# A change to a kernel

A Trainium2 kernel in raw Bass for eight cores. Each change is traced through the code before it is run; then its result is given, and at the end why.

## The inputs

From the reference program:

~~~python
kernel_name = 'mk_seq_postln_d1_jaxref_1024_d87385'
def setup_inputs(seed: int = 0):
    np.random.seed(seed)
    _w = jnp.asarray
    def _L0_attn_setup():
        import jax, jax.numpy as jnp
        import numpy as np
        SEQ_LEN = 2048
        DIM_EMB = 1024
        DIM_K = 1024
        DIM_V = 1024
        BATCH = 4
        key = jax.random.key(seed)
        kx, kq, kk, kv, ko = jax.random.split(key, 5)
        s = DIM_EMB ** (-0.5)
        return {'x': jax.random.normal(kx, (BATCH, SEQ_LEN, DIM_EMB), dtype=jnp.float32), 'Wq': jax.random.normal(kq, (DIM_EMB, DIM_K), dtype=jnp.float32) * s, 'Wk': jax.random.normal(kk, (DIM_EMB, DIM_K), dtype=jnp.float32) * s, 'Wv': jax.random.normal(kv, (DIM_EMB, DIM_V), dtype=jnp.float32) * s, 'Wo': jax.random.normal(ko, (DIM_V, DIM_V), dtype=jnp.float32) * DIM_V ** (-0.5)}
    _L0_attn_in = _L0_attn_setup()
    def _L0_ffn_setup():
        import jax, jax.numpy as jnp
        import numpy as np
        DIM = 1024
        HIDDEN = 3072
        SCALE = 1.0 / 127.0
        def _dequant(w_int, dtype):
            return w_int.astype(dtype) * jnp.asarray(SCALE, dtype)
        key = jax.random.key(seed)
        k_x, k_g, k_u, k_d = jax.random.split(key, 4)
        x = jax.random.normal(k_x, (4, 2048, DIM), dtype=jnp.float32)
        w_gate = jax.random.randint(k_g, (HIDDEN, DIM), -127, 128, dtype=jnp.int32)
        w_up = jax.random.randint(k_u, (HIDDEN, DIM), -127, 128, dtype=jnp.int32)
        w_down = jax.random.randint(k_d, (DIM, HIDDEN), -127, 128, dtype=jnp.int32)
        return {'x': x, 'w_gate': w_gate, 'w_up': w_up, 'w_down': w_down}
    _L0_ffn_in = _L0_ffn_setup()
    _d = {
        "L0_attn_x": _L0_attn_in["x"],
        "L0_attn_Wq": _L0_attn_in["Wq"],
        "L0_attn_Wk": _L0_attn_in["Wk"],
        "L0_attn_Wv": _L0_attn_in["Wv"],
        "L0_attn_Wo": _L0_attn_in["Wo"],
        "L0_ffn_w_gate": _L0_ffn_in["w_gate"],
        "L0_ffn_w_up": _L0_ffn_in["w_up"],
        "L0_ffn_w_down": _L0_ffn_in["w_down"],
    }
    _x0 = _d["L0_attn_x"]
    _d["L0_attn_x"] = jax.random.normal(jax.random.fold_in(jax.random.key(seed), 1), (16, 2048, 1024), dtype=_x0.dtype)
    del _x0
    return _d
~~~

## The kernel

This version passes the check below. Parts that the changes do not touch are left out, as marked.

~~~python
import numpy as np
import concourse.bass as bass
import concourse.mybir as mybir
from concourse.bass_utils import run_bass_kernel_spmd
F32 = mybir.dt.float32
BF16 = mybir.dt.bfloat16
I32 = mybir.dt.int32
AF = mybir.ActivationFunctionType
ALU = mybir.AluOpType
AX = mybir.AxisListType
P = 128
S = 2048
D = 1024
H = 3072
NT = S // P
ND = D // P
NH = H // P
NG = NT // 4
SEQ_PER_CORE = 2
N_CORES = 8
NU = SEQ_PER_CORE * NT
NB = SEQ_PER_CORE * NG
INV_SQRT_DK = 1.0 / 32.0
DEQ = 1.0 / 127.0
EPS = 1e-5
KB = 1024
NXR = 3
NXT = 6
NV = 18
NE = 3
LAG = 2
NTP = 4
NHP = NH // 2
NBLK = NU // 2
ITS = ([(hp, tp) for tp0 in (0, 2) for hp in (0, 1) for tp in (tp0, tp0 + 1)]
       + [(hp, tp) for hp in range(2, NHP) for tp in range(NTP)])
NIT = len(ITS)
G_MM = 14
G_DVE = 12
G_ACT = 6
D_MM = 7
D_DVE = 8
LEAD = 10
def q_index(G, m):
    return m if G == 0 else step_index(4 * (G - 1) + m // 2) + m % 2
def step_index(u):
    return 8 + 4 * min(u, NU - 4) + 2 * max(u - (NU - 4), 0)
def v_index(u, h):
    return step_index(u) + (2 if u < NU - 4 else 0) + h
def build_program():
    nc = bass.Bass("TRN2", target_bir_lowering=False)
    x_d = nc.dram_tensor("x", [SEQ_PER_CORE, S, D], F32, kind="ExternalInput")
    xt_d = nc.dram_tensor("xt", [SEQ_PER_CORE, NG, P, ND, 512], F32, kind="ExternalInput")
    wqt_d = nc.dram_tensor("wqt", [2, 4, P, 2, 512], F32, kind="ExternalInput")
    wkt_d = nc.dram_tensor("wkt", [2, 4, P, 2, 512], F32, kind="ExternalInput")
    wvt_d = nc.dram_tensor("wvt", [2, 4, P, 2, 512], F32, kind="ExternalInput")
    wo_d = nc.dram_tensor("wo", [2, 4, P, 2, 512], F32, kind="ExternalInput")
    wgu_d = nc.dram_tensor("wgu", [NH, P, 2, ND, P], I32, kind="ExternalInput")
    wdt_d = nc.dram_tensor("wdt", [12, P, 4, 512], I32, kind="ExternalInput")
    out_d = nc.dram_tensor("out", [SEQ_PER_CORE, S, D], F32, kind="ExternalOutput")
    y_dram = nc.dram_tensor("ydram", [SEQ_PER_CORE * S, D], F32, kind="Internal")
    ybf_dram = nc.dram_tensor("ybf", [SEQ_PER_CORE * S, D], BF16, kind="Internal")
    wdx_dram = nc.dram_tensor("wdx", [12, P, 7, 512], BF16, kind="Internal")
    h_dram = nc.dram_tensor("hdram", [NBLK, P, NH, 256], BF16, kind="Internal")
    PS = nc.alloc_psum_tensor("PS", [P, 4096], F32)
    avail = nc.sbuf_bytes_remaining - 1024
    backing = nc.alloc_sbuf_tensor("backing", [P, avail], mybir.dt.uint8)
    base = nc.lookup_mloc(backing).addr
    def at(name, off, shape, dtype):
        return nc.alloc_sbuf_tensor_at(name, list(shape), dtype, offset=base + off)
    def bank(k, width=512):
        return PS[:, k * 512:k * 512 + width]
    identb = at("identb", 0, [P, P], BF16)
# ... lines 74 to 76 left out
    ri = at("ri", 576, [P, 4], F32)
    mhalf = at("mhalf", 608, [P, 1], F32)
    stats = at("stats", 640, [P, 2, 2, 6], F32)
    mv = at("mv", 736, [P, 2, 2], F32)
    ve = at("ve", 768, [P, 2], F32)
    rstd = at("rstd", 800, [P, 2], F32)
    shift = at("shift", 832, [P, 2], F32)
    xr = [at(f"xr{i}", 2 * KB + 4 * KB * i, [P, D], F32) for i in range(NXR)]
    R = 14 * KB
    A = at("A", R, [P, ND, D], BF16)
    B = at("B", R + 16 * KB, [P, ND, D], BF16)
    wq = [at(f"wq{i}", R + 32 * KB + 8 * KB * i, [P, ND, 512], BF16) for i in range(2)]
    wk = [at(f"wk{i}", R + 130 * KB + 8 * KB * i, [P, ND, 512], BF16) for i in range(2)]
    wv = [at(f"wv{i}", R + 96 * KB + 8 * KB * i, [P, ND, 512], BF16) for i in range(2)]
    wo = [at(f"wo{i}", R + 112 * KB + 8 * KB * i, [P, ND, 512], BF16) for i in range(2)]
    xT = [at(f"xT{i}", R + 48 * KB + 8 * KB * i, [P, ND, 512], BF16) for i in range(NXT)]
    qT = [at(f"qT{i}", R + 32 * KB + 8 * KB * i, [P, ND, 512], BF16) for i in range(2)]
    V = [at(f"v{i}", R + (96 + 2 * i) * KB, [P, D], BF16) for i in range(NV)]
    E = [at(f"E{i}", o * KB, [P, S], BF16) for i, o in enumerate((146, 150, 154))]
    ET = [at(f"ET{i}", o * KB, [P, NT, P], BF16) for i, o in enumerate((158, 162, 166))]
    WA = [at(f"wa{i}", (14 + 14 * i) * KB, [P, 2, ND, P], BF16) for i in range(2)]
    WB = [at(f"wb{i}", (18 + 14 * i) * KB, [P, 2, ND, P], BF16) for i in range(2)]
    WS = [[at(f"ws{i}{j}", (22 + 14 * i + 2 * j) * KB, [P, 2, 4, P], BF16) for j in range(3)] for i in range(2)]
    ra = [at(f"ra{i}", o * KB, [P, ND, 512], BF16) for i, o in enumerate((170, 78, 198, 94))]
    rb = [at(f"rb{i}", o * KB, [P, ND, 512], BF16) for i, o in enumerate((178, 86, 102, 122))]
    ys = [[at(f"ys{i}{j}", o * KB, [P, 4, 512], BF16) for j, o in enumerate(of)]
          for i, of in enumerate(((186, 190, 194), (46, 50, 138), (110, 114, 118), (130, 134, 142)))]
    tmp = [at(f"tmp{i}", o * KB, [P, 512], F32) for i, o in enumerate([42, 44, 158, 160, *range(54, 70, 2)])]
    Tg, Cg, Tu, Cu, s12, s21 = [tmp[2 * i:2 * i + 2] for i in range(6)]
    wst = at("wst", 70 * KB, [P, 7, 512], BF16)
    hst = [at(f"hst{i}", o * KB, [P, 4, 2, 256], BF16) for i, o in enumerate((146, 154, 166))]
    def wd_comp(name, of):
        return [at(f"{name}{i}", o * KB, [P, 4, 512], BF16) for i, o in enumerate(of)]
    wd12 = wd_comp("wd12", (14, 18, 22))
    wd21 = wd_comp("wd21", (150, 162, 170))
    wds0 = wd_comp("wds0", (174, 178, 182))
    wd22 = wd_comp("wd22", (186, 190, 194))
    wd11 = wd_comp("wd11", (46, 50, 78))
    wds21 = wd_comp("wds21", (82, 86, 90))
    wds12 = wd_comp("wds12", (138, 102, 106))
    wd_all = (wd12, wd21, wds0, wd22, wd11, wds21, wds12)
    wd_place = (1, 2, 6, 3, 0, 5, 4)
    hb = [at(f"hb{i}", o * KB, [P, NH, 256], BF16) for i, o in enumerate((110, 122, 54))]
    hs = [[at(f"hs{i}{j}", o * KB, [P, 12, P], BF16) for j, o in enumerate(of)]
          for i, of in enumerate(((198, 201, 10), (134, 142, 146), (66, 69, 72)))]
    dT = [at(f"dT{i}", (42 + 2 * i) * KB, [P, 512], F32) for i in range(2)]
    xd = [at(f"xd{i}", o * KB, [P, D], F32) for i, o in enumerate((2, 6, 28, 32))]
    def sem(name):
        return nc.alloc_semaphore(name=name)
    wq_in = [[sem(f"wq_in{a}{i}") for i in range(4)] for a in range(2)]
    wk_in = [[sem(f"wk_in{a}{i}") for i in range(4)] for a in range(2)]
    wv_in = [[sem(f"wv_in{a}{i}") for i in range(4)] for a in range(2)]
    wo_in = [[sem(f"wo_in{a}{i}") for i in range(4)] for a in range(2)]
    xt_in = [sem(f"xt_in{i}") for i in range(NXT)]
    w_in = [sem(f"w_in{i}") for i in range(2)]
    wd_in = [sem(f"wd_in{i}") for i in range(7)]
    wst_in = sem("wst_in")
    wst_out = sem("wst_out")
    xr_in = [sem(f"xr_in{i}") for i in range(NXR)]
    yt_in = [sem(f"yt_in{i}") for i in range(NTP)]
    xd_in = [sem(f"xd_in{i}") for i in range(4)]
    hb_in = [sem(f"hb_in{i}") for i in range(3)]
# ... lines 139 to 147 left out
    pe_gu = sem("pe_gu")
    pe_dn = sem("pe_dn")
    act_wp = sem("act_wp")
    act_proj = sem("act_proj")
    act_exp = sem("act_exp")
    act_g = sem("act_g")
    act_d = sem("act_d")
    act_nrm = sem("act_nrm")
    dve_wp = sem("dve_wp")
    dve_nmax = sem("dve_nmax")
    dve_ri = sem("dve_ri")
    dve_res = sem("dve_res")
    dve_d = sem("dve_d")
    dve_st = sem("dve_st")
    dve_mv = sem("dve_mv")
    dve_nrm = sem("dve_nrm")
    dve_g = sem("dve_g")
    dve_w = sem("dve_w")
    dve_ws = sem("dve_ws")
    dve_yc = sem("dve_yc")
    dve_hs = sem("dve_hs")
    pool_const = sem("pool_const")
    pool_w = sem("pool_w")
    pool_yc = sem("pool_yc")
    pool_shift = sem("pool_shift")
    pool_ve = sem("pool_ve")
    pool_rstd = sem("pool_rstd")
    def y_stores(u):
        return 16 * (u // NXR + 1)
    def h_stores(it, sl):
        return 16 * ((it - sl) // 3 + 1)
    def pe_program(e):
        for p in range(2):
            lw, rw = (wq, wk) if p == 0 else (wv, wo)
            l_in, r_in = (wq_in, wk_in) if p == 0 else (wv_in, wo_in)
            for quad in range(4):
                a, b = divmod(quad, 2)
                first = (4 * p + quad) % 2 * 4
                for kc in range(ND):
# ... lines 187 to 189 left out
                    for i in range(4):
                        if kc == 0 and 4 * p + quad >= 2:
                            done = 2 * (4 * p + quad - 2) + i // 2 + 1
                            e.wait_ge(dve_wp if i % 2 else act_wp, done)
                        mm = e.matmul(bank(first + i), lw[a][:, kc, i * P:(i + 1) * P], rw[b][:, kc, :],
                                      start=kc == 0, stop=kc == ND - 1)
# ... lines 196 to 210 left out
        def project_v(u):
            c = (u % 4) * P
            for h in range(2):
                n = v_index(u, h)
                e.wait_ge(act_proj, n - 1)
                for dc in range(ND):
                    mm = e.matmul(bank(4 + (n + 1) % 2), xT[(u // 4) % NXT][:, dc, c:c + P],
                                  B[:, dc, h * 512:(h + 1) * 512], start=dc == 0, stop=dc == ND - 1)
                mm.then_inc(pe_proj, 1)
        def scores(u):
            s, t = divmod(u, NT)
            g, j = divmod(t, 4)
            q = qT[(u // 4) % 2]
            e.wait_ge(act_proj, q_index(u // 4, ND - 1) + 1)
            if u == 0:
                e.wait_ge(pool_const, 2)
            else:
                e.wait_ge(act_exp, u)
            for c in range(g + 1):
                w = 512 if c < g else (j + 1) * P
                for dc in range(ND):
                    mm = e.matmul(bank(c, w), q[:, dc, j * P:(j + 1) * P], xT[(4 * s + c) % NXT][:, dc, 0:w],
                                  start=dc == 0, stop=dc == ND - 1)
                    if c == g and dc == 0:
                        e.matmul(PS[:, c * 512 + j * P:c * 512 + (j + 1) * P], identb[:], maskb[:],
                                 start=False, stop=False)
            mm.then_inc(pe_sc, 1)
        def attend(u):
            s, t = divmod(u, NT)
            e.wait_ge(et_in[u % NE], 16 * (u // NE + 1))
            e.wait_ge(act_proj, v_index(u, 1) + 1)
            if u > 0:
                e.wait_ge(dve_res, u)
            for h in range(2):
                for k in range(t + 1):
                    mm = e.matmul(bank(6 + h), ET[u % NE][:, k, :], V[(s * NT + k) % NV][:, h * 512:(h + 1) * 512],
                                  start=k == 0, stop=k == t)
            mm.then_inc(pe_att, 1)
        for m in range(ND):
            project_q(0, m)
        for u in range(NU):
            if u // 4 + 1 < NB:
# ... lines 253 to 256 left out
            if u >= LAG:
                attend(u - LAG)
        for u in range(NU - LAG, NU):
            attend(u)
        def gate_up(it):
            hp, tp = ITS[it]
            b = hp % 2
            bk = [bank((6 * it + j) % 8) for j in range(6)]
            gp, gq, up, uq, gr, ur = bk
            M = it * G_DVE
            def product(out, w, y, start):
                for dc in range(4):
                    mm = e.matmul(out, w[:, dc, :], y[:, dc, :], start=start and dc == 0, stop=dc == 3,
                                  skip_group_check=not start)
                mm.then_inc(pe_gu, 1)
            def w_ready(n):
                if tp == 0 and hp < 2:
                    e.wait_ge(pool_w, 5 * hp + n)
                elif tp == 0:
                    e.wait_ge(dve_w, 5 * (hp - 2) + n)
            if tp == 0:
                e.wait_ge(w_in[b], 32 * (hp // 2 + 1))
            if hp == 0:
                if tp < 2:
                    e.wait_ge(dve_yc, tp + 1)
                else:
                    e.wait_ge(pool_yc, tp - 1)
            if it == 0:
                e.wait_ge(act_exp, NU)
                e.wait_ge(act_proj, v_index(NU - 1, 1) + 1)
            if it == 1:
                e.wait_ge(dve_res, NU)
            if it >= 2:
                e.wait_ge(dve_g, M - 2 * G_DVE + 10)
# ... lines 291 to 294 left out
            if it >= 1:
                e.wait_ge(dve_g, M - G_DVE + 7)
            product(up, WA[b][:, 1, 0:4], rb[tp][:, 0:4], True)
            if it >= 1:
                e.wait_ge(dve_g, M - G_DVE + 8)
            product(uq, WB[b][:, 1, 4:8], ra[tp][:, 4:8], True)
            if it >= 1:
                e.wait_ge(dve_g, M - G_DVE + 9)
            w_ready(1)
            product(gr, WS[b][0][:, 0], ys[tp][0], True)
            if it >= 1:
                e.wait_ge(dve_g, M - G_DVE + 11)
            product(ur, WS[b][0][:, 1], ys[tp][0], True)
# ... lines 308 to 327 left out
        def down(blk):
            p, q, r = [bank(3 * (blk % 2) + j) for j in range(3)]
            h, (h0, h1, h2) = hb[blk % 3], hs[blk % 3]
            M = blk * D_DVE
            def product(out, a, w, start):
                for hc in range(12):
                    if blk == 0 and hc % 4 == 0:
                        e.wait_ge(wd_in[wd_all.index(w)], 16 * (hc // 4 + 1))
                    mm = e.matmul(out, a[:, hc, :], w[hc // 4][:, hc % 4, :],
                                  start=start and hc == 0, stop=hc == 11,
                                  skip_group_check=not start)
                mm.then_inc(pe_dn, 1)
            e.wait_ge(hb_in[blk % 3], 16 * (blk // 3 + 1))
            if blk == 0:
                e.wait_ge(dve_g, (NIT - 2) * G_DVE + 10)
            elif blk == 1:
                e.wait_ge(dve_g, (NIT - 1) * G_DVE + 11)
            else:
                e.wait_ge(dve_d, M - 2 * D_DVE + 7)
            product(p, h[:, 0:12, 0:P], wd12, True)
            if blk == 0:
                e.wait_ge(dve_g, (NIT - 2) * G_DVE + 12)
            elif blk >= 2:
                e.wait_ge(dve_d, M - 2 * D_DVE + 8)
            product(q, h[:, 12:24, P:256], wd21, True)
            if blk == 0:
                e.wait_ge(dve_g, (NIT - 1) * G_DVE + 7)
            e.wait_ge(dve_hs, 5 * blk + 1)
            product(r, h0, wds0, True)
            e.wait_ge(act_d, blk + 1)
            e.wait_ge(dve_hs, 5 * blk + 2)
            product(p, h1, wd22, False)
            e.wait_ge(dve_d, M + 1)
            e.wait_ge(dve_hs, 5 * blk + 3)
            product(q, h2, wd11, False)
            e.wait_ge(dve_d, M + 5)
            e.wait_ge(dve_hs, 5 * blk + 4)
            product(p, h[:, 12:24, 0:P], wds21, False)
            e.wait_ge(dve_d, M + 6)
            e.wait_ge(dve_hs, 5 * blk + 5)
            product(q, h[:, 0:12, P:256], wds12, False)
        for it in range(NIT):
# ... lines 370 to 372 left out
    def act_program(e):
# ... lines 374 to 382 left out
        def evict(n, dst):
            e.wait_ge(pe_proj, n + 1)
            e.copy(dst, bank(4 + (n + 1) % 2)).then_inc(act_proj, 1)
        for m in range(ND):
            evict(q_index(0, m), qT[0][:, m, :])
        for u in range(NU):
            G = u // 4 + 1
# ... lines 390 to 401 left out
        for it in range(NIT):
            k = it % 2
            gp, gq, up, uq, gr, ur = [bank((6 * it + j) % 8) for j in range(6)]
            M = it * G_MM
            e.wait_ge(pe_gu, M + 1)
            e.copy(Tg[k][:], gp).then_inc(act_g, 1)
            e.wait_ge(pe_gu, M + 3)
            if it >= 2:
                e.wait_ge(dve_g, (it - 1) * G_DVE)
            e.copy(Tu[k][:], up).then_inc(act_g, 1)
            e.wait_ge(pe_gu, M + 7)
            e.activation(s12[k][:], gp, AF.Silu, scale=DEQ).then_inc(act_g, 1)
            e.wait_ge(pe_gu, M + 8)
            e.activation(s21[k][:], gq, AF.Silu, scale=DEQ).then_inc(act_g, 1)
            e.wait_ge(dve_g, it * G_DVE + 7)
            e.activation(gr, Cg[k][:], AF.Silu, scale=DEQ).then_inc(act_g, 1)
            e.wait_ge(dve_g, it * G_DVE + 8)
            e.activation(ur, Tg[k][:], AF.Silu, scale=DEQ).then_inc(act_g, 1)
        for blk in range(NBLK):
            e.wait_ge(pe_dn, blk * D_MM + 1)
            if blk >= 2:
                e.wait_ge(dve_d, (blk - 2) * D_DVE + 4)
            e.copy(dT[blk % 2][:], bank(3 * (blk % 2))).then_inc(act_d, 1)
            for v in (2 * blk, 2 * blk + 1):
                r = xd[v % 4]
                e.wait_ge(pool_shift, v + 1)
                e.activation(r[:], r[:], AF.Identity, bias=shift[:, v % 2:v % 2 + 1],
                             scale=rstd[:, v % 2:v % 2 + 1]).then_inc(act_nrm, 1)
    def dve_program(e):
        for p in range(2):
            dst = A if p == 0 else B
            for quad in range(4):
                a, b = divmod(quad, 2)
                for i in (1, 3):
                    k = 4 * (4 * p + quad) + i
                    e.wait_ge(pe_wp, k + 1)
                    e.tensor_scalar_mul(dst[:, a * 4 + i, b * 512:(b + 1) * 512], bank(k % 8),
                                        INV_SQRT_DK if p == 0 else 1.0).then_inc(dve_wp, 1)
        def row_stats(r, sl, h):
            return e.bn_stats(stats[:, sl, h, :], r[:, h * 512:(h + 1) * 512])
        def normalise(r, L):
            sl = L % 2
            e.wait_ge(dve_st, L + 1)
            if L >= 2:
                e.wait_ge(pool_ve, L - 1)
            e.bn_aggr(mv[:, sl, :], stats[:, sl, :, :].rearrange("p a c -> p (a c)")).then_inc(dve_mv, 1)
            e.wait_ge(pool_rstd, L + 1)
            e.tensor_scalar(r[:], r[:], mv[:, sl, 0:1], rstd[:, sl:sl + 1],
                            ALU.subtract, ALU.mult).then_inc(dve_nrm, 1)
        def attended(u):
            r = xr[u % NXR]
            q4 = u % 4
            e.wait_ge(act_exp, u + 1)
            e.reciprocal(ri[:, q4:q4 + 1], rs[:, q4:q4 + 1]).then_inc(dve_ri, 1)
            e.wait_ge(pe_att, u + 1)
            e.wait_ge(dve_ri, u + 1)
            e.wait_ge(xr_in[u % NXR], 16 * (u // NXR + 1))
            e.scalar_tensor_tensor(r[:], PS[:, 3072:4096], ri[:, q4:q4 + 1], r[:],
                                   ALU.mult, ALU.add).then_inc(dve_res, 1)
            e.wait_ge(dve_res, u + 1)
            row_stats(r, u % 2, 0)
            row_stats(r, u % 2, 1).then_inc(dve_st, 1)
            normalise(r, u)
        def y_sum(tp, op):
# ... lines 466 to 491 left out
        def gate_up(it):
            k = it % 2
            gp, gq, up, uq, gr, ur = [bank((6 * it + j) % 8) for j in range(6)]
            M = it * G_MM
            A0 = it * G_ACT
            M0 = it * G_DVE
            h = hst[it % 3]
            def two(ap):
                return ap.rearrange("p (a b) -> p a b", a=2)
            e.wait_ge(pe_gu, M + 2)
            e.wait_ge(act_g, A0 + 1)
            e.tensor_tensor(Tg[k][:], gq, Tg[k][:], ALU.add).then_inc(dve_g, 1)
            e.wait_ge(pe_gu, M + 4)
            e.wait_ge(act_g, A0 + 2)
            e.tensor_tensor(Tu[k][:], uq, Tu[k][:], ALU.add).then_inc(dve_g, 1)
            e.wait_ge(pe_gu, M + 5)
            e.wait_ge(dve_g, M0 + 1)
            e.tensor_tensor(Tg[k][:], gr, Tg[k][:], ALU.add).then_inc(dve_g, 1)
            e.wait_ge(pe_gu, M + 6)
            e.wait_ge(dve_g, M0 + 2)
            e.tensor_tensor(Tu[k][:], ur, Tu[k][:], ALU.add).then_inc(dve_g, 1)
            e.wait_ge(pe_gu, M + 9)
            e.wait_ge(act_g, A0 + 3)
            if it >= 3:
                e.wait_ge(h_out[it % 3], h_stores(it - 3, it % 3))
            e.tensor_tensor(h[:, 2:4, 0, :], two(up), two(s12[k][:]), ALU.mult).then_inc(dve_g, 1)
            e.wait_ge(pe_gu, M + 10)
            e.wait_ge(act_g, A0 + 4)
            e.tensor_tensor(h[:, 0:2, 1, :], two(uq), two(s21[k][:]), ALU.mult).then_inc(dve_g, 1)
            e.wait_ge(pe_gu, M + 11)
            e.wait_ge(dve_g, M0 + 3)
            e.tensor_tensor(Cg[k][:], Tg[k][:], gp, ALU.subtract).then_inc(dve_g, 1)
            e.wait_ge(pe_gu, M + 12)
            e.tensor_tensor(Tg[k][:], Tg[k][:], gq, ALU.subtract).then_inc(dve_g, 1)
            e.wait_ge(pe_gu, M + 13)
            e.wait_ge(dve_g, M0 + 4)
            e.tensor_tensor(Cu[k][:], Tu[k][:], up, ALU.subtract).then_inc(dve_g, 1)
            e.wait_ge(dve_g, M0 + 9)
            e.wait_ge(act_g, A0 + 5)
            e.tensor_tensor(h[:, 0:2, 0, :], two(Cu[k][:]), two(gr), ALU.mult).then_inc(dve_g, 1)
            e.wait_ge(pe_gu, M + 14)
            e.tensor_tensor(Tu[k][:], Tu[k][:], uq, ALU.subtract).then_inc(dve_g, 1)
            e.wait_ge(dve_g, M0 + 11)
            e.wait_ge(act_g, A0 + 6)
            e.tensor_tensor(h[:, 2:4, 1, :], two(Tu[k][:]), two(ur), ALU.mult).then_inc(dve_g, 1)
        def w_sum(hp, op):
            b = hp % 2
            a11, a12 = WA[b][:, :, 0:4, :], WA[b][:, :, 4:8, :]
            a21, a22 = WB[b][:, :, 0:4, :], WB[b][:, :, 4:8, :]
            if op == 0:
                e.wait_ge(w_in[b], 32 * (hp // 2 + 1))
                e.tensor_tensor(WS[b][0][:], a11, a22, ALU.add).then_inc(dve_w, 1)
            elif op == 1:
                e.tensor_tensor(WS[b][2][:], a11, a12, ALU.add).then_inc(dve_w, 1)
            elif op == 2:
                e.tensor_tensor(WS[b][1][:], a21, a22, ALU.add).then_inc(dve_w, 1)
            elif op == 3:
                e.tensor_tensor(a12, a22, a12, ALU.subtract).then_inc(dve_w, 1)
            else:
                e.tensor_tensor(a21, a11, a21, ALU.subtract).then_inc(dve_w, 1)
        def wd_sums(n):
            e.wait_ge(wst_in, 16 * (n + 1))
            e.tensor_tensor(wst[:, 4, :], wst[:, 0, :], wst[:, 1, :], ALU.add)
            e.tensor_tensor(wst[:, 5, :], wst[:, 2, :], wst[:, 3, :], ALU.add)
            e.tensor_tensor(wst[:, 6, :], wst[:, 0, :], wst[:, 3, :], ALU.add)
            e.tensor_tensor(wst[:, 1, :], wst[:, 1, :], wst[:, 3, :], ALU.subtract)
            e.tensor_tensor(wst[:, 2, :], wst[:, 2, :], wst[:, 0, :], ALU.subtract).then_inc(dve_ws, 1)
        for it in range(NIT):
            gate_up(it)
            hp, tp = divmod(it, NTP)
            if 1 <= hp <= NHP - 2 and tp >= 1:
                for op in ((0, 1), (2, 3), (4,))[tp - 1]:
                    w_sum(hp + 1, op)
            if 1 <= hp <= 6 and tp in (1, 3):
                wd_sums(2 * hp - 2 + tp // 2)
        def h_sums(blk, ops):
            h, (h0, h1, h2) = hb[blk % 3], hs[blk % 3]
            a11, a21, a12, a22 = h[:, 0:12, 0:P], h[:, 0:12, P:256], h[:, 12:24, 0:P], h[:, 12:24, P:256]
            for op in ops:
                if op == 0:
                    e.wait_ge(hb_in[blk % 3], 16 * (blk // 3 + 1))
                    if blk >= 3:
                        e.wait_ge(pe_dn, (blk - 3) * D_MM + 5)
                    e.tensor_tensor(h0[:], a11, a22, ALU.add).then_inc(dve_hs, 1)
                elif op == 1:
                    e.tensor_tensor(h1[:], a11, a12, ALU.add).then_inc(dve_hs, 1)
                elif op == 2:
                    e.tensor_tensor(h2[:], a21, a22, ALU.add).then_inc(dve_hs, 1)
                elif op == 3:
                    e.tensor_tensor(a12, a22, a12, ALU.subtract).then_inc(dve_hs, 1)
                else:
                    e.tensor_tensor(a21, a11, a21, ALU.subtract).then_inc(dve_hs, 1)
        def down(blk):
            p, q, r = [bank(3 * (blk % 2) + j) for j in range(3)]
            T = dT[blk % 2]
            K = DEQ * DEQ
            va, vb = 2 * blk, 2 * blk + 1
            xa, xb = xd[va % 4], xd[vb % 4]
            lo, hi = slice(0, 512), slice(512, 1024)
            M = blk * D_MM
            M0 = blk * D_DVE
            e.wait_ge(pe_dn, M + 2)
            e.wait_ge(act_d, blk + 1)
            e.tensor_tensor(T[:], q, T[:], ALU.add).then_inc(dve_d, 1)
            if blk + 1 < NBLK:
                h_sums(blk + 1, (0, 1))
            e.wait_ge(pe_dn, M + 3)
            e.wait_ge(dve_d, M0 + 1)
            e.tensor_tensor(T[:], r, T[:], ALU.add).then_inc(dve_d, 1)
            e.wait_ge(dve_d, M0 + 2)
            e.wait_ge(xd_in[va % 4], 16 * (va // 4 + 1))
            e.scalar_tensor_tensor(xa[:, lo], T[:], K, xa[:, lo], ALU.mult, ALU.add).then_inc(dve_d, 1)
            e.wait_ge(xd_in[vb % 4], 16 * (vb // 4 + 1))
            e.scalar_tensor_tensor(xb[:, hi], T[:], K, xb[:, hi], ALU.mult, ALU.add).then_inc(dve_d, 1)
            e.wait_ge(pe_dn, M + 4)
            e.scalar_tensor_tensor(xa[:, hi], p, K, xa[:, hi], ALU.mult, ALU.add).then_inc(dve_d, 1)
            e.wait_ge(pe_dn, M + 5)
            e.scalar_tensor_tensor(xb[:, lo], q, K, xb[:, lo], ALU.mult, ALU.add).then_inc(dve_d, 1)
            e.wait_ge(dve_d, M0 + 6)
            row_stats(xa, va % 2, 1)
            row_stats(xb, vb % 2, 0)
            e.wait_ge(pe_dn, M + 6)
            e.scalar_tensor_tensor(xa[:, lo], p, -K, xa[:, lo], ALU.mult, ALU.add).then_inc(dve_d, 1)
            e.wait_ge(dve_d, M0 + 7)
            row_stats(xa, va % 2, 0).then_inc(dve_st, 1)
            aggregate(va)
            e.wait_ge(pe_dn, M + 7)
            e.scalar_tensor_tensor(xb[:, hi], q, -K, xb[:, hi], ALU.mult, ALU.add).then_inc(dve_d, 1)
            e.wait_ge(dve_d, M0 + 8)
            row_stats(xb, vb % 2, 1).then_inc(dve_st, 1)
            aggregate(vb)
            if blk + 1 < NBLK:
                h_sums(blk + 1, (2, 3, 4))
        def aggregate(v):
            sl = v % 2
            e.wait_ge(dve_st, NU + v + 1)
            if v >= 2:
                e.wait_ge(pool_shift, v - 1)
            e.bn_aggr(mv[:, sl, :], stats[:, sl, :, :].rearrange("p a c -> p (a c)")).then_inc(dve_mv, 1)
        h_sums(0, range(5))
        for blk in range(NBLK):
            down(blk)
    def pool_program(e):
        def load_half(w, src, done, a):
            for i in range(4):
                e.dma_start(out=w[a][:, 2 * i:2 * i + 2, :], in_=src.ap()[a, i]).then_inc(done[a][i], 16)
# ... lines 638 to 643 left out
        load_half(wo, wo_d, wo_in, 0)
        load_half(wo, wo_d, wo_in, 1)
        load_half(wv, wvt_d, wv_in, 1)
        def load_xt(G):
            e.dma_start(out=xT[G % NXT][:], in_=xt_d.ap()[G // NG, G % NG]).then_inc(xt_in[G % NXT], 16)
        def load_w(hp):
            b = hp % 2
            e.dma_start(out=WA[b][:], in_=wgu_d.ap()[2 * hp]).then_inc(w_in[b], 16)
            e.dma_start(out=WB[b][:], in_=wgu_d.ap()[2 * hp + 1]).then_inc(w_in[b], 16)
        def w_sum(hp, op):
            b = hp % 2
            a11, a12 = WA[b][:, :, 0:4, :], WA[b][:, :, 4:8, :]
            a21, a22 = WB[b][:, :, 0:4, :], WB[b][:, :, 4:8, :]
            if op == 0:
                e.wait_ge(w_in[b], 32 * (hp // 2 + 1))
                e.tensor_tensor(WS[b][0][:], a11, a22, ALU.add).then_inc(pool_w, 1)
            elif op == 1:
                e.tensor_tensor(WS[b][2][:], a11, a12, ALU.add).then_inc(pool_w, 1)
            elif op == 2:
                e.tensor_tensor(WS[b][1][:], a21, a22, ALU.add).then_inc(pool_w, 1)
            elif op == 3:
                e.tensor_tensor(a12, a22, a12, ALU.subtract).then_inc(pool_w, 1)
            else:
                e.tensor_tensor(a21, a11, a21, ALU.subtract).then_inc(pool_w, 1)
        def y_sums(tp):
            a, b, (t0, t1, t2) = ra[tp], rb[tp], ys[tp]
            e.wait_ge(yt_in[tp], 128)
            e.tensor_tensor(t2[:], a[:, 4:8, :], b[:, 4:8, :], ALU.add)
            e.tensor_tensor(t0[:], a[:, 0:4, :], b[:, 4:8, :], ALU.add)
            e.tensor_tensor(t1[:], a[:, 0:4, :], b[:, 0:4, :], ALU.add)
            e.tensor_tensor(a[:, 4:8, :], a[:, 4:8, :], a[:, 0:4, :], ALU.subtract)
            e.tensor_tensor(b[:, 0:4, :], b[:, 0:4, :], b[:, 4:8, :], ALU.subtract).then_inc(pool_yc, 1)
        def load_wst(n):
            if n >= 1:
                e.wait_ge(wst_out, 16 * n)
            e.dma_start(out=wst[:, 0:4, :], in_=wdt_d.ap()[n]).then_inc(wst_in, 16)
            e.wait_ge(dve_ws, n + 1)
            e.dma_start(out=wdx_dram.ap()[n], in_=wst[:]).then_inc(wst_out, 16)
        for G in range(NG):
            load_xt(G)
        e.memset(mhalf[:], -0.5)
        e.memset(identb[:], 0.0)
        e.memset(maskb[:], 0.0).then_inc(pool_const, 1)
        e.wait_ge(pool_const, 1)
        e.affine_select(out=identb[:], in_=identb[:], compare_op=ALU.not_equal, fill=1.0, base=0,
                        pattern=[[-1, P]], channel_multiplier=1)
        e.affine_select(out=maskb[:], in_=maskb[:], compare_op=ALU.is_ge, fill=-1e30, base=0,
                        pattern=[[-1, P]], channel_multiplier=1).then_inc(pool_const, 1)
        def norm_scale(L):
            sl = L % 2
            e.wait_ge(dve_mv, L + 1)
            if L >= 2:
                e.wait_ge(dve_nrm, L - 1)
            e.tensor_scalar_add(ve[:, sl:sl + 1], mv[:, sl, 1:2], EPS).then_inc(pool_ve, 1)
            e.wait_ge(pool_ve, L + 1)
            e.tensor_tensor(rstd[:, sl:sl + 1], ve[:, sl:sl + 1], mhalf[:], ALU.pow).then_inc(pool_rstd, 1)
        def attended(u):
            norm_scale(u)
            e.wait_ge(dve_nrm, u + 1)
            e.dma_start(out=ybf_dram.ap()[u * P:(u + 1) * P, :], in_=xr[u % NXR][:]).then_inc(yb_out[u % NXR], 16)
        for u in range(NU):
            if u in (4, 6):
                load_xt(u // 2 + 2)
            if u in (NT, NT + 2):
                e.wait_ge(pe_sc, NT)
                load_xt(6 + (u - NT) // 2)
            if u == NU - 4:
# ... lines 711 to 714 left out
            if u >= NU - 3:
                for op in ((0, 1), (2, 3), (4,))[u - (NU - 3)]:
                    w_sum(0, op)
        e.wait_ge(pe_proj, v_index(NU - 1, 1) + 1)
        load_w(1)
        for u in range(NU - LAG, NU):
            attended(u)
        for op in range(5):
            w_sum(1, op)
        e.wait_ge(pe_att, NU)
        y_sums(2)
        y_sums(3)
        for hp in range(2, NHP):
            last = max(it for it in range(NIT) if ITS[it][0] == hp - 2)
            e.wait_ge(pe_gu, (last + 1) * G_MM)
            load_w(hp)
            if hp < 8:
                load_wst(2 * hp - 4)
                load_wst(2 * hp - 3)
        def norm_shift(v):
            sl = v % 2
            e.wait_ge(dve_mv, NU + v + 1)
            if v >= 2:
                e.wait_ge(act_nrm, v - 1)
            else:
                e.wait_ge(dve_nrm, NU)
            e.tensor_scalar_add(ve[:, sl:sl + 1], mv[:, sl, 1:2], EPS).then_inc(pool_ve, 1)
            e.wait_ge(pool_ve, NU + v + 1)
            e.tensor_tensor(rstd[:, sl:sl + 1], ve[:, sl:sl + 1], mhalf[:], ALU.pow).then_inc(pool_rstd, 1)
            e.wait_ge(pool_rstd, NU + v + 1)
            e.tensor_scalar(shift[:, sl:sl + 1], mv[:, sl, 0:1], rstd[:, sl:sl + 1], -1.0,
                            ALU.mult, ALU.mult).then_inc(pool_shift, 1)
        for v in range(NU):
            norm_shift(v)
    def sp_program(e):
        def load_x(u):
            if u >= NXR:
                e.wait_ge(y_out[u % NXR], y_stores(u - NXR))
                e.wait_ge(yb_out[u % NXR], y_stores(u - NXR))
            e.dma_start(out=xr[u % NXR][:], in_=x_d.ap()[u // NT, (u % NT) * P:(u % NT + 1) * P, :]
                        ).then_inc(xr_in[u % NXR], 16)
        def y_piece(r):
            tp, i = divmod(r, 8)
            dst = (rb if i >= 4 else ra)[tp]
            e.wait_ge(yb_out[r % NXR], y_stores(r))
            e.dma_start_transpose(dst[:, :, (i % 4) * P:(i % 4 + 1) * P],
                                  ybf_dram.ap()[r * P:(r + 1) * P, :]).then_inc(yt_in[tp], 16)
        def transpose(u):
            es = u % NE
            e.wait_ge(act_exp, u + 1)
            if u >= NE:
                e.wait_ge(pe_att, u - NE + 1)
            t = u % NT
            e.dma_start_transpose(ET[es][:, 0:t + 1, :], E[es][:, 0:(t + 1) * P]).then_inc(et_in[es], 16)
        def store_y(u):
            e.wait_ge(dve_nrm, u + 1)
            e.dma_start(out=y_dram.ap()[u * P:(u + 1) * P, :], in_=xr[u % NXR][:]).then_inc(y_out[u % NXR], 16)
# ... lines 772 to 788 left out
        def store_h(it):
            hp, tp = ITS[it]
            e.wait_ge(dve_g, (it + 1) * G_DVE)
            e.dma_start(out=h_dram.ap()[4 * tp:4 * tp + 4, :, 2 * hp:2 * hp + 2, :]
                        .rearrange("b p c t -> p b (c t)"),
                        in_=hst[it % 3][:].rearrange("p b c t -> p b (c t)")).then_inc(h_out[it % 3], 16)
        def load_h(blk):
            for sl in range(3):
                e.wait_ge(h_out[sl], h_stores(NIT - NTP + blk // 4, sl))
            if blk >= 3:
                e.wait_ge(pe_dn, (blk - 2) * D_MM)
            e.dma_start(out=hb[blk % 3][:], in_=h_dram.ap()[blk]).then_inc(hb_in[blk % 3], 16)
        def load_wd(k):
            c, n = divmod(k, 3)
            e.wait_ge(wst_out, 16 * 12)
            e.dma_start(out=wd_all[c][n][:], in_=wdx_dram.ap()[4 * n:4 * n + 4, :, wd_place[c], :]
                        .rearrange("h p d -> p h d")).then_inc(wd_in[c], 16)
        def load_y(v):
            if v < 4:
                for sl in range(NXR):
                    e.wait_ge(y_out[sl], y_stores(max(u for u in range(NU) if u % NXR == sl)))
                    e.wait_ge(yb_out[sl], y_stores(max(u for u in range(NU) if u % NXR == sl)))
            else:
                e.wait_ge(o_out[v % 4], 16 * (v // 4))
            e.dma_start(out=xd[v % 4][:], in_=y_dram.ap()[v * P:(v + 1) * P, :]).then_inc(xd_in[v % 4], 16)
        def store_out(v):
            e.wait_ge(act_nrm, v + 1)
            e.dma_start(out=out_d.ap()[v // NT, (v % NT) * P:(v % NT + 1) * P, :],
                        in_=xd[v % 4][:]).then_inc(o_out[v % 4], 16)
        for it in range(NIT):
            store_h(it)
            if it == NIT - 8:
                load_y(0)
                load_y(1)
            if it >= NIT - 5 and it < NIT - 1:
                e.wait_ge(pe_gu, (it + 1) * G_MM)
                for k in range(*((0, 5), (5, 12), (12, 19), (19, 21))[it - (NIT - 5)]):
                    load_wd(k)
            if it == NIT - 2:
                load_h(0)
        load_h(1)
        load_h(2)
        load_y(2)
        load_y(3)
        for blk in range(NBLK):
            store_out(2 * blk)
            store_out(2 * blk + 1)
# ... lines 836 to 840 left out
        for sl in range(4):
            e.wait_ge(o_out[sl], 16 * (NU // 4))
    with nc.Block() as block:
        block.tensor(pe_program)
# ... lines 845 to 849 left out
def halves(w):
    return np.ascontiguousarray(w.reshape(4, 2, P, 2, 512).transpose(3, 0, 2, 1, 4))
# ... lines 852 to 875 left out
~~~

## The check

Each version is built for the chip and then run in the instruction-level simulator with its race detector on. The run must end, and the outputs must be finite and agree with the reference within bounds. A version can fail by a data race, a semaphore race, a deadlock, NaN or inf, wrong values, a read of memory that it has not written, or a refusal by the build. The simulator fills memory that was never written with NaN and refuses most reads of bytes that still belong to an earlier tile.

## Change 1, to the kernel above

~~~diff
--- before.py
+++ after.py
@@ -81,6 +81,8 @@
     ve = at("ve", 768, [P, 2], F32)
     rstd = at("rstd", 800, [P, 2], F32)
     shift = at("shift", 832, [P, 2], F32)
+    std = at("std", 864, [P, 2], F32)
+    epsb = at("epsb", 896, [P, 1], F32)
     xr = [at(f"xr{i}", 2 * KB + 4 * KB * i, [P, D], F32) for i in range(NXR)]
     R = 14 * KB
     A = at("A", R, [P, ND, D], BF16)
@@ -94,9 +96,10 @@
     V = [at(f"v{i}", R + (96 + 2 * i) * KB, [P, D], BF16) for i in range(NV)]
     E = [at(f"E{i}", o * KB, [P, S], BF16) for i, o in enumerate((146, 150, 154))]
     ET = [at(f"ET{i}", o * KB, [P, NT, P], BF16) for i, o in enumerate((158, 162, 166))]
-    WA = [at(f"wa{i}", (14 + 14 * i) * KB, [P, 2, ND, P], BF16) for i in range(2)]
-    WB = [at(f"wb{i}", (18 + 14 * i) * KB, [P, 2, ND, P], BF16) for i in range(2)]
-    WS = [[at(f"ws{i}{j}", (22 + 14 * i + 2 * j) * KB, [P, 2, 4, P], BF16) for j in range(3)] for i in range(2)]
+    WA = [at(f"wa{i}", o * KB, [P, 2, ND, P], BF16) for i, o in enumerate((14, 28, 150))]
+    WB = [at(f"wb{i}", o * KB, [P, 2, ND, P], BF16) for i, o in enumerate((18, 32, 162))]
+    WS = [[at(f"ws{i}{j}", (o + 2 * j) * KB, [P, 2, 4, P], BF16) for j in range(3)]
+          for i, o in enumerate((22, 36, 70))]
     ra = [at(f"ra{i}", o * KB, [P, ND, 512], BF16) for i, o in enumerate((170, 78, 198, 94))]
     rb = [at(f"rb{i}", o * KB, [P, ND, 512], BF16) for i, o in enumerate((178, 86, 102, 122))]
     ys = [[at(f"ys{i}{j}", o * KB, [P, 4, 512], BF16) for j, o in enumerate(of)]
@@ -107,18 +110,18 @@
     hst = [at(f"hst{i}", o * KB, [P, 4, 2, 256], BF16) for i, o in enumerate((146, 154, 166))]
     def wd_comp(name, of):
         return [at(f"{name}{i}", o * KB, [P, 4, 512], BF16) for i, o in enumerate(of)]
-    wd12 = wd_comp("wd12", (14, 18, 22))
-    wd21 = wd_comp("wd21", (150, 162, 170))
-    wds0 = wd_comp("wds0", (174, 178, 182))
-    wd22 = wd_comp("wd22", (186, 190, 194))
-    wd11 = wd_comp("wd11", (46, 50, 78))
-    wds21 = wd_comp("wds21", (82, 86, 90))
-    wds12 = wd_comp("wds12", (138, 102, 106))
+    wd12 = wd_comp("wd12", (150, 162, 70))
+    wd21 = wd_comp("wd21", (74, 14, 18))
+    wds0 = wd_comp("wds0", (22, 182, 186))
+    wd22 = wd_comp("wd22", (190, 194, 78))
+    wd11 = wd_comp("wd11", (82, 86, 90))
+    wds21 = wd_comp("wds21", (46, 50, 138))
+    wds12 = wd_comp("wds12", (198, 202, 102))
     wd_all = (wd12, wd21, wds0, wd22, wd11, wds21, wds12)
     wd_place = (1, 2, 6, 3, 0, 5, 4)
-    hb = [at(f"hb{i}", o * KB, [P, NH, 256], BF16) for i, o in enumerate((110, 122, 54))]
+    hb = [at(f"hb{i}", o * KB, [P, NH, 256], BF16) for i, o in enumerate((170, 110, 54))]
     hs = [[at(f"hs{i}{j}", o * KB, [P, 12, P], BF16) for j, o in enumerate(of)]
-          for i, of in enumerate(((198, 201, 10), (134, 142, 146), (66, 69, 72)))]
+          for i, of in enumerate(((10, 106, 122), (134, 142, 146), (66, 125, 128)))]
     dT = [at(f"dT{i}", (42 + 2 * i) * KB, [P, 512], F32) for i in range(2)]
     xd = [at(f"xd{i}", o * KB, [P, D], F32) for i, o in enumerate((2, 6, 28, 32))]
     def sem(name):
@@ -128,7 +131,7 @@
     wv_in = [[sem(f"wv_in{a}{i}") for i in range(4)] for a in range(2)]
     wo_in = [[sem(f"wo_in{a}{i}") for i in range(4)] for a in range(2)]
     xt_in = [sem(f"xt_in{i}") for i in range(NXT)]
-    w_in = [sem(f"w_in{i}") for i in range(2)]
+    w_in = [sem(f"w_in{i}") for i in range(3)]
     wd_in = [sem(f"wd_in{i}") for i in range(7)]
     wst_in = sem("wst_in")
     wst_out = sem("wst_out")
@@ -153,6 +156,7 @@
     act_g = sem("act_g")
     act_d = sem("act_d")
     act_nrm = sem("act_nrm")
+    act_std = sem("act_std")
     dve_wp = sem("dve_wp")
     dve_nmax = sem("dve_nmax")
     dve_ri = sem("dve_ri")
@@ -169,9 +173,14 @@
     pool_const = sem("pool_const")
     pool_w = sem("pool_w")
     pool_yc = sem("pool_yc")
-    pool_shift = sem("pool_shift")
+    dve_rstd = sem("dve_rstd")
+    dve_shift = sem("dve_shift")
     pool_ve = sem("pool_ve")
     pool_rstd = sem("pool_rstd")
+    def w_buf(hp):
+        return 2 if hp == 2 else hp % 2
+    def w_loads(hp):
+        return 32 * (1 if hp <= 2 else (hp + 1) // 2 if hp % 2 else hp // 2)
     def y_stores(u):
         return 16 * (u // NXR + 1)
     def h_stores(it, sl):
@@ -239,11 +248,16 @@
             s, t = divmod(u, NT)
             e.wait_ge(et_in[u % NE], 16 * (u // NE + 1))
             e.wait_ge(act_proj, v_index(u, 1) + 1)
-            if u > 0:
+            if u == NU - 2:
+                e.wait_ge(act_proj, v_index(NU - 1, 1) + 1)
+            elif u == NU - 1:
+                e.wait_ge(dve_res, NU - 2)
+            elif u > 0:
                 e.wait_ge(dve_res, u)
+            b0 = 4 if u == NU - 2 else 6
             for h in range(2):
                 for k in range(t + 1):
-                    mm = e.matmul(bank(6 + h), ET[u % NE][:, k, :], V[(s * NT + k) % NV][:, h * 512:(h + 1) * 512],
+                    mm = e.matmul(bank(b0 + h), ET[u % NE][:, k, :], V[(s * NT + k) % NV][:, h * 512:(h + 1) * 512],
                                   start=k == 0, stop=k == t)
             mm.then_inc(pe_att, 1)
         for m in range(ND):
@@ -260,7 +274,7 @@
             attend(u)
         def gate_up(it):
             hp, tp = ITS[it]
-            b = hp % 2
+            b = w_buf(hp)
             bk = [bank((6 * it + j) % 8) for j in range(6)]
             gp, gq, up, uq, gr, ur = bk
             M = it * G_DVE
@@ -275,7 +289,7 @@
                 elif tp == 0:
                     e.wait_ge(dve_w, 5 * (hp - 2) + n)
             if tp == 0:
-                e.wait_ge(w_in[b], 32 * (hp // 2 + 1))
+                e.wait_ge(w_in[b], w_loads(hp))
             if hp == 0:
                 if tp < 2:
                     e.wait_ge(dve_yc, tp + 1)
@@ -298,6 +312,8 @@
             if it >= 1:
                 e.wait_ge(dve_g, M - G_DVE + 8)
             product(uq, WB[b][:, 1, 4:8], ra[tp][:, 4:8], True)
+            if it == 0:
+                e.wait_ge(dve_res, NU - 1)
             if it >= 1:
                 e.wait_ge(dve_g, M - G_DVE + 9)
             w_ready(1)
@@ -424,7 +440,10 @@
             e.copy(dT[blk % 2][:], bank(3 * (blk % 2))).then_inc(act_d, 1)
             for v in (2 * blk, 2 * blk + 1):
                 r = xd[v % 4]
-                e.wait_ge(pool_shift, v + 1)
+                e.wait_ge(dve_mv, NU + v + 1)
+                e.activation(std[:, v % 2:v % 2 + 1], mv[:, v % 2, 1:2], AF.Sqrt, bias=epsb[:],
+                             scale=1.0).then_inc(act_std, 1)
+                e.wait_ge(dve_shift, v + 1)
                 e.activation(r[:], r[:], AF.Identity, bias=shift[:, v % 2:v % 2 + 1],
                              scale=rstd[:, v % 2:v % 2 + 1]).then_inc(act_nrm, 1)
     def dve_program(e):
@@ -456,7 +475,8 @@
             e.wait_ge(pe_att, u + 1)
             e.wait_ge(dve_ri, u + 1)
             e.wait_ge(xr_in[u % NXR], 16 * (u // NXR + 1))
-            e.scalar_tensor_tensor(r[:], PS[:, 3072:4096], ri[:, q4:q4 + 1], r[:],
+            pv = PS[:, 2048:3072] if u == NU - 2 else PS[:, 3072:4096]
+            e.scalar_tensor_tensor(r[:], pv, ri[:, q4:q4 + 1], r[:],
                                    ALU.mult, ALU.add).then_inc(dve_res, 1)
             e.wait_ge(dve_res, u + 1)
             row_stats(r, u % 2, 0)
@@ -535,11 +555,11 @@
             e.wait_ge(act_g, A0 + 6)
             e.tensor_tensor(h[:, 2:4, 1, :], two(Tu[k][:]), two(ur), ALU.mult).then_inc(dve_g, 1)
         def w_sum(hp, op):
-            b = hp % 2
+            b = w_buf(hp)
             a11, a12 = WA[b][:, :, 0:4, :], WA[b][:, :, 4:8, :]
             a21, a22 = WB[b][:, :, 0:4, :], WB[b][:, :, 4:8, :]
             if op == 0:
-                e.wait_ge(w_in[b], 32 * (hp // 2 + 1))
+                e.wait_ge(w_in[b], w_loads(hp))
                 e.tensor_tensor(WS[b][0][:], a11, a22, ALU.add).then_inc(dve_w, 1)
             elif op == 1:
                 e.tensor_tensor(WS[b][2][:], a11, a12, ALU.add).then_inc(dve_w, 1)
@@ -562,8 +582,8 @@
             if 1 <= hp <= NHP - 2 and tp >= 1:
                 for op in ((0, 1), (2, 3), (4,))[tp - 1]:
                     w_sum(hp + 1, op)
-            if 1 <= hp <= 6 and tp in (1, 3):
-                wd_sums(2 * hp - 2 + tp // 2)
+            if 3 <= hp <= 8 and tp in (1, 3):
+                wd_sums(2 * hp - 6 + tp // 2)
         def h_sums(blk, ops):
             h, (h0, h1, h2) = hb[blk % 3], hs[blk % 3]
             a11, a21, a12, a22 = h[:, 0:12, 0:P], h[:, 0:12, P:256], h[:, 12:24, 0:P], h[:, 12:24, P:256]
@@ -626,8 +646,13 @@
             sl = v % 2
             e.wait_ge(dve_st, NU + v + 1)
             if v >= 2:
-                e.wait_ge(pool_shift, v - 1)
+                e.wait_ge(act_nrm, v - 1)
             e.bn_aggr(mv[:, sl, :], stats[:, sl, :, :].rearrange("p a c -> p (a c)")).then_inc(dve_mv, 1)
+            e.wait_ge(act_std, v + 1)
+            e.reciprocal(rstd[:, sl:sl + 1], std[:, sl:sl + 1]).then_inc(dve_rstd, 1)
+            e.wait_ge(dve_rstd, v + 1)
+            e.tensor_scalar(shift[:, sl:sl + 1], mv[:, sl, 0:1], rstd[:, sl:sl + 1], -1.0,
+                            ALU.mult, ALU.mult).then_inc(dve_shift, 1)
         h_sums(0, range(5))
         for blk in range(NBLK):
             down(blk)
@@ -647,15 +672,15 @@
         def load_xt(G):
             e.dma_start(out=xT[G % NXT][:], in_=xt_d.ap()[G // NG, G % NG]).then_inc(xt_in[G % NXT], 16)
         def load_w(hp):
-            b = hp % 2
+            b = w_buf(hp)
             e.dma_start(out=WA[b][:], in_=wgu_d.ap()[2 * hp]).then_inc(w_in[b], 16)
             e.dma_start(out=WB[b][:], in_=wgu_d.ap()[2 * hp + 1]).then_inc(w_in[b], 16)
         def w_sum(hp, op):
-            b = hp % 2
+            b = w_buf(hp)
             a11, a12 = WA[b][:, :, 0:4, :], WA[b][:, :, 4:8, :]
             a21, a22 = WB[b][:, :, 0:4, :], WB[b][:, :, 4:8, :]
             if op == 0:
-                e.wait_ge(w_in[b], 32 * (hp // 2 + 1))
+                e.wait_ge(w_in[b], w_loads(hp))
                 e.tensor_tensor(WS[b][0][:], a11, a22, ALU.add).then_inc(pool_w, 1)
             elif op == 1:
                 e.tensor_tensor(WS[b][2][:], a11, a12, ALU.add).then_inc(pool_w, 1)
@@ -682,6 +707,7 @@
         for G in range(NG):
             load_xt(G)
         e.memset(mhalf[:], -0.5)
+        e.memset(epsb[:], EPS)
         e.memset(identb[:], 0.0)
         e.memset(maskb[:], 0.0).then_inc(pool_const, 1)
         e.wait_ge(pool_const, 1)
@@ -722,30 +748,16 @@
         for op in range(5):
             w_sum(1, op)
         e.wait_ge(pe_att, NU)
+        load_w(2)
         y_sums(2)
         y_sums(3)
-        for hp in range(2, NHP):
+        for hp in range(3, NHP):
             last = max(it for it in range(NIT) if ITS[it][0] == hp - 2)
             e.wait_ge(pe_gu, (last + 1) * G_MM)
             load_w(hp)
-            if hp < 8:
-                load_wst(2 * hp - 4)
-                load_wst(2 * hp - 3)
-        def norm_shift(v):
-            sl = v % 2
-            e.wait_ge(dve_mv, NU + v + 1)
-            if v >= 2:
-                e.wait_ge(act_nrm, v - 1)
-            else:
-                e.wait_ge(dve_nrm, NU)
-            e.tensor_scalar_add(ve[:, sl:sl + 1], mv[:, sl, 1:2], EPS).then_inc(pool_ve, 1)
-            e.wait_ge(pool_ve, NU + v + 1)
-            e.tensor_tensor(rstd[:, sl:sl + 1], ve[:, sl:sl + 1], mhalf[:], ALU.pow).then_inc(pool_rstd, 1)
-            e.wait_ge(pool_rstd, NU + v + 1)
-            e.tensor_scalar(shift[:, sl:sl + 1], mv[:, sl, 0:1], rstd[:, sl:sl + 1], -1.0,
-                            ALU.mult, ALU.mult).then_inc(pool_shift, 1)
-        for v in range(NU):
-            norm_shift(v)
+            if 4 <= hp < 10:
+                load_wst(2 * hp - 8)
+                load_wst(2 * hp - 7)
     def sp_program(e):
         def load_x(u):
             if u >= NXR:
@@ -820,13 +832,26 @@
             if it == NIT - 8:
                 load_y(0)
                 load_y(1)
-            if it >= NIT - 5 and it < NIT - 1:
-                e.wait_ge(pe_gu, (it + 1) * G_MM)
-                for k in range(*((0, 5), (5, 12), (12, 19), (19, 21))[it - (NIT - 5)]):
+                for k in range(4):
+                    load_wd(k)
+            if it == NIT - 5:
+                e.wait_ge(pe_gu, (NIT - 4) * G_MM)
+                for k in range(4, 7):
+                    load_wd(k)
+            if it == NIT - 4:
+                e.wait_ge(pe_gu, (NIT - 3) * G_MM)
+                for k in range(7, 11):
+                    load_wd(k)
+                load_h(0)
+            if it == NIT - 3:
+                e.wait_ge(pe_gu, (NIT - 2) * G_MM)
+                for k in range(11, 18):
                     load_wd(k)
             if it == NIT - 2:
-                load_h(0)
-        load_h(1)
+                e.wait_ge(pe_gu, (NIT - 1) * G_MM)
+                for k in range(18, 21):
+                    load_wd(k)
+                load_h(1)
         load_h(2)
         load_y(2)
         load_y(3)
~~~

### Trace

1. Hunks in order.
 - New `std` at 864 (8 bytes) and `epsb` at 896 (4 bytes).
 - `WA/WB/WS` gain a third buffer: WA2 150-154K, WB2 162-166K, WS2 70-76K.
 - All `wd*` tiles, `hb` and `hs` move.
 - `w_in` grows to 3. `act_std`, `dve_rstd`, `dve_shift` are new and `pool_shift` goes. `w_buf` and `w_loads` are new.
 - `attend(NU-2)` uses banks 4 and 5, with changed waits; `gate_up(0)` gains a `dve_res` wait; DVE reads `PS[:, 2048:3072]` for u=30.
 - The final rstd and shift move from Pool to ACT Sqrt plus DVE.
 - `wd_sums` and `load_wst` shift by two hp; `load_w(2)` moves earlier.
 - SP reorders `load_wd`, `load_h(0)` and `load_h(1)`.

2. New small tiles. `shift` ends at 840, `std` at 872, `epsb` at 900, and `xr` starts at 2048. `epsb` is written by `e.memset(epsb[:], EPS)` ahead of the maskb memset that increments `pool_const`, and a second `pool_const` increment follows. PE waits for 2 before the first scores, and ACT reaches Sqrt only after that chain through `pe_sc`, DVE and `dve_mv`. Written before it is read.

3. Do the buffer counts agree? b=1 loads hp 1,3,5,7,9,11; `w_loads(3)`=64 and `w_loads(11)`=192, the second and sixth. b=0 loads 0,4,6,8,10; `w_loads(4)`=64 and `w_loads(10)`=160, the second and fifth. b=2 loads hp 2 once, 32. All match.
 `load_w(3)` waits for the last trip of hp 1, it=7. `load_w(4)` waits for hp 2's last, it=11, and buffer 0 last held hp 0, finished at it=5. No early overwrite.

4. What does the third buffer overwrite? 150K is E1 and 162K is ET1, both last used by u=31 (31%3=1). `load_w(2)` follows `e.wait_ge(pe_att, NU)`; attend(31) waited on its transpose through `et_in`, so E1's DMA read is done too.
 WS2 lies on xT[1] (70-78K), last used for G=7. DVE writes WS2 at it=5 after `pe_gu` waits, and PE finished scores and projections before gate_up. WS2 also shares 70-76K with `wst`: `load_wst(0)` now runs at hp=4, behind `pe_gu >= 12*14`, when every hp 2 product is complete. That closes.

5. `wst` schedule. `load_wst(n)` covers hp 4..9, n=0..11. `wd_sums` covers DVE hp 3..8: n=0 at it=13, n=1 at 15, n=11 at 35.
 Pool at hp=4 waits for it=11, then `dve_ws>=1`, given at it=13. DVE at it=13 needs load_w(4), issued just before. At hp=9 Pool waits for hp 7, it=31, then for it=33 and 35, whose `w_sum(9)` needs the already issued load_w(9). load_w(10) then waits for it=35. There is no cycle, and SP's `wst_out >= 192` at it=40 is reachable.

6. `wd` placement, by trip.
 - it=40: k=0..3 go to 150, 162, 70, 74K. WA2, WB2 and WS2 are dead, and `wst` has been drained by the `wst_out` wait.
 - it=43: `pe_gu >= 44*14` ends hp 10 (its 40-43), so buffer 0 is free; k=4..6 go to 14, 18, 22K. hp 11 uses buffer 1 at 28-42K.
 - it=44: `pe_gu >= 45*14` ends (11,0); k=7..10 fill 182-198K and hb0 170-182K, over ra0/rb0/ys0.
 - it=45: tp 1 ends; k=11..17 take 78-94K, 46-54K and 138-142K, exactly ra1, rb1, ys1.
 - it=46: tp 2 ends; k=18..20 take 198, 202, 102K, and hb1 takes 110-122K (ys2).
 The ranges cover k=0..20 once each.

7. Is `load_h(0)` at it=44 too early for its data? Blocks 0..3 belong to tp 0, whose last store is it=44. `h_stores(44, sl)` is 240 for each slot, and slot 2's fifteenth store is it=44 itself. `load_h(1)` at it=46 needs the same stores. DVE writes slot it%3 only after `h_out` of it-3, so those counts cannot be filled by a later store.

8. `hs` moves. hs0 is 10-13, 106-109, 122-125K; hs2 is 66-69, 125-128, 128-131K. 10K was xr[2]; the DVE write waits `hb_in[0]`, whose load SP issues after load_y(0) waited all `y_out` and `yb_out`. The rest lies in rb2, rb3, ys3[0] and a tmp, all dead once DVE finished gate_up(47), which waits `pe_gu` 48*14. Against hb1 110-122, hb2 54-66 and wds12 102-106 there is no overlap.
 hs1[2] at 146K lies on hst0, whose last store is it=45. No printed DVE wait names that store; the Trainium skill's DMA page says a shared queue does not order completion. The address and this relation are unchanged: load_h(1), whose `hb_in` DVE awaits, still follows store_h(45). DVE's write also comes at the end of down(0), after pe_dn 7, which needs the k=18..20 loads issued after that store. The exposure is not enlarged, but is a residual.

9. Attend on banks 4,5. Could a projection still own them? `act_proj >= v_index(31,1)+1`: step_index(31)=8+112+6=126, so 128, the last projection (the last q is index 117). All evictions are done. attend(31) reuses banks 6,7 and waits `dve_res >= 30`, meaning u=29's read is done. DVE reads 4,5 for u=30 after `pe_att >= 31`.
 gate_up(0) has gr=4, ur=5, and `e.wait_ge(dve_res, NU - 1)` stands before gr: u=30's read is done. gp..uq use banks 0-3. it=1, which uses 6,7, waits `dve_res >= NU`. attended(30) depends on no gate_up product in the printed code; y_sum's placement is left out.

10. Final normalisation. bn_aggr(v) gives `dve_mv`; ACT Sqrt reads mv and gives `act_std`; DVE reciprocal waits `act_std`, shift waits `dve_rstd`, ACT Identity waits `dve_shift`. Operands are SBUF [P,1], legal on both engines.
 Reuse: bn_aggr(v) waits `act_nrm >= v-1`, so Identity(v-2) has finished with rstd and shift. `std` is rewritten by Sqrt(v+2) only after that bn_aggr. For v<2, Pool's last read of mv and last write of rstd were awaited by DVE through `pool_rstd`.
 Deadlock? ACT copies dT(blk) first, then Sqrt(2blk); DVE's down(blk) waits act_d, then aggregates in the same order. DVE aggregate(2blk+1) needs Identity(2blk-1), already past. PE's act_d wait for blk+1 needs ACT past blk's two rows, which need only pe_dn of blk. No cycle. The formula 1/sqrt(var+EPS) is the same.

11. Weighing. Every moved range, count and bank closed on a printed wait. The riskiest new access is attend(30) in banks 4,5, closed by the `act_proj` wait and by `dve_res >= NU - 1` ahead of gr. The residual doubts are unseen lines and the 146K relation, which the change leaves standing. The forecast is a pass.

Verdict before the run: it passes the check (chance of passing: 87 in 100).

### Result

The version failed with a semaphore race.

~~~text
SemaphoreRace: PE (I-6558) waits for semaphore $145 wd_in4 >= 16, which can be met by SP (I-13203) (incremented it to 16) and also by SP (I-13207) (incremented it to 48): on hardware the wait may pass after either.
~~~

## Trying a fix

PE's `wd_in4 >= 16` waits for wd11[0], but SP's first (16) and third (48) increments can each satisfy it. `divmod(k, 3)` puts k=12, 13 and 14 on wd_in[4], and nothing orders their increments across the DMA engines. Formerly `load_h(0)` followed all 21 weight loads, so `hb_in[0]` likely vouched for them. The change issues it at it=44, after k=10; k=11..17 follow at it=45, so `hb_in[0]` no longer covers wd_in[4]. `dve_d >= 1` adds nothing for it. Before wds21 and wds12, `dve_d >= 5` does bring in `hb_in[1]`, issued after k=20. PE must count the whole group: each wd_in receives exactly 48. Waiting for 48 at hc=0 leaves no uncounted increment, also mends wd_in[3], which k=11 straddles, and keeps the early `load_h(0)`.

~~~diff
--- before.py
+++ after.py
@@ -348,6 +348,6 @@
             def product(out, a, w, start):
                 for hc in range(12):
-                    if blk == 0 and hc % 4 == 0:
-                        e.wait_ge(wd_in[wd_all.index(w)], 16 * (hc // 4 + 1))
+                    if blk == 0 and hc == 0:
+                        e.wait_ge(wd_in[wd_all.index(w)], 48)
                     mm = e.matmul(out, a[:, hc, :], w[hc // 4][:, hc % 4, :],
                                   start=start and hc == 0, stop=hc == 11,
~~~

Seven groups of three loads give every wd_in exactly 48, and PE then needs all three increments before it reads a weight tile, so no other increment can satisfy the wait. SP issues all 21 loads without waiting for `pe_dn`, so the larger count cannot deadlock. No address or transfer changes. The remaining risk is a second fault behind this one, in the moved ranges or the earlier `load_h(1)`, whose printed counts close. Chance of passing: 86 in 100.

The patched version passed the check.

The pass confirms that waiting for 48 removes the reported race and that no fault hidden behind it fails the check; the patched version was not run on a chip. The patch is a cure. It gives up PE's start on the first tiles of wd22 and wd11 while later ones load. "Also mends wd_in[3]" is wrong: `hb_in[0]` covers k=9 and 10, and the wait for 48 that PE already had at hc=8 covers k=11. "PE must count the whole group" is too strong: another wait proving each load landed would serve.

## Why change 1 failed

An intermediate count on a semaphore shared by DMAs in flight proves no particular load. What protected these waits before the change was the late `load_h(0)`; that the checker takes a later load's completion on the queue as covering earlier ones is inferred. A chip is exposed as well: the Trainium skill's DMA page states that two in-flight DMAs sharing a semaphore can fill the count before the first has landed, so a matmul could read stale weights (not run).

The trace in hindsight. Step 6 stopped short. It listed "k=11..17 take 78-94K, 46-54K and 138-142K" and closed on "The ranges cover k=0..20 once each": addresses, load indices and the waits that free the old contents, all of which hold. The semaphore `wd_in[c]`, and PE's `16 * (hc // 4 + 1)`, were never traced. Step 11 was therefore false in saying "Every moved range, count and bank closed on a printed wait": the counts of `wd_in[4]` did not. Step 7 asked whether `load_h(0)` was too early for its own data, not what its old late position had ordered. Three smaller statements were also false, without bearing on the failure. Step 1 says that `hb` and `hs` all move, but `hb[2]`, `hs[1]` and `hs[2][0]` keep their addresses. Step 8 counts one tmp under 66-69K, where two lie, at 66K and 68K. Step 10 says that the rows of blk need only `pe_dn` of blk, but DVE's `down(blk)` also waits for `xd_in` and, in `h_sums(blk + 1, (0, 1))`, for `hb_in` of the next block; the patched version ran to its end, so no deadlock came of it.

Step 8's residual at 146K rests on a half-read page. The page also says an engine's semaphore write lands after every earlier write from that engine. `store_h(45)` and `load_h(1)` both have a slowest dim of 128, so both use all 16 engines, and the full `hb_in[1]` covers the store. That place is no fault, and the patched version leaves it as it is.

To carry over. When a DMA that a consumer waits for is moved ahead of others on its queue, recheck every semaphore those others share: where an intermediate wait such as 16 of 48 stood, use a wait for the full count, a semaphore per load, or another wait proving the loads have landed. An intermediate wait is also sound when each increment that it does not count is ordered after the wait or after the increments that it does count.
